# A change to a kernel

A Trainium2 kernel in raw Bass. Each change is traced through the code before it is run; then its result is given, and at the end why.

## The inputs

The reference program's inputs, by name, type and shape:

~~~text
L0_attn_x: float32 [4, 1024, 256]
L0_attn_mask: bool [512, 512]
L0_attn_Wq: float32 [256, 256]
L0_attn_Wk: float32 [256, 256]
L0_attn_Wv: float32 [256, 256]
L0_attn_Wout: float32 [256, 256]
L0_ffn_gate_w: float32 [10, 256]
L0_ffn_gate_b: float32 [10]
L0_ffn_expert_w: float32 [8, 256, 256]
L0_ffn_expert_b: float32 [8, 256]
L1_attn_Wq: float32 [256, 256]
L1_attn_Wk: float32 [16, 256]
L1_attn_Wv: float32 [16, 256]
L1_ffn_w_freq_real: float32 [256, 256]
L1_ffn_w_freq_imag: float32 [256, 256]
L1_ffn_bias: float32 [256]
~~~

## The kernel

This version passes the check below. Parts that the changes do not touch are left out, as marked.

~~~python
from contextlib import ExitStack
import numpy as np
import concourse.bass as bass
from concourse import mybir
F32 = mybir.dt.float32
BF16 = mybir.dt.bfloat16
U32 = mybir.dt.uint32
F32R = mybir.dt.float32r
ALU = mybir.AluOpType
ACT = mybir.ActivationFunctionType
AX = mybir.AxisListType
P = 128
B, S, D, H = 4, 1024, 256, 16
DH = D // H
KC = D // P
TILES = B * S // P
CHUNK = 4
CHUNKS = TILES // CHUNK
CT = CHUNK * P
HG = 4
GROUPS = B * H // HG
GF = HG * DH
HALVES = 2 * GROUPS
HQ = S // 2
KT = S // P
QT = HQ // P
PARTS = 2
Q_PARTS = (0, 0, 1)
K_PARTS = (0, 1, 0)
ROWS = len(Q_PARTS) * DH
ROW_TILE = 64
HPS = HG // 2
# ... lines 33 to 39 left out
def ge(engine, semaphore, value):
    if isinstance(value, int) and value <= 0:
        return
    engine.wait_ge(semaphore, value)
def ge_bare(engine, semaphore, value):
    if not isinstance(value, int):
# ... lines 46 to 48 left out
class Chain:
    def __init__(self, engine, semaphore):
        self.engine, self.semaphore, self.base, self.count = engine, semaphore, 0, 0
    def then(self, instruction, bare=False):
        instruction.then_inc(self.semaphore, 1)
        self.count += 1
        (ge_bare if bare else ge)(self.engine, self.semaphore, self.base + self.count)
def chunk_loop(engine, body, first, last=CHUNKS - 1, chain=None, per_chunk=0):
# ... lines 57 to 59 left out
    before = chain.count if chain else 0
    with engine.Fori(0, loops) as J:
        if chain:
            chain.base, chain.count = J * (2 * per_chunk), before
        body(J, lead)
        body(J, lead + 1)
        assert not chain or chain.count == before + 2 * per_chunk, (chain.count, before)
    if chain:
        chain.base = (loops - 1) * 2 * per_chunk
    for c in range(lead + 2 * loops, last + 1):
        body(0, c)
def on(J, u, by=0):
    return not isinstance(J, int) or 0 <= u + by < CHUNKS
class Memory:
    def __init__(self, nc, ctx):
        def sb(name, shape, dt=F32):
            return ctx.enter_context(nc.sbuf_tensor(name, shape, dt))
        self.x = sb("x_res", [P, TILES, D])
        self.z = sb("z_res", [P, GROUPS, KT, GF])
        self.v = sb("v_res", [P, GROUPS, KT, GF])
        self.mean = sb("mean_first", [P, TILES])
        self.rstd = sb("rstd_first", [P, TILES])
        self.q_stack = sb("q_stack", [P, 4, HPS, HQ], F32R)
        self.k_stack = sb("k_stack", [P, 2, HPS, S], F32R)
        self.v_group = sb("v_group", [P, 2, KT, HG, VW])
        self.scratch = sb("scratch", [P, SCRATCH])
        self.ident = sb("ident", [P, P])
        self.wout = sb("wout", [P, KC, D])
        self.wq1 = sb("wq1", [P, KC, D])
        self.wk1 = sb("wk1", [P, KC, DH])
        self.wv1 = sb("wv1", [P, KC, DH])
        self.gate_w = sb("gate_w_sb", [P, KC, GATES])
        self.gate_b = sb("gate_b_sb", [P, GATES])
        self.expert_w = sb("expert_w_sb", [P, KC, EXPERTS, D])
        self.expert_b = sb("expert_b_sb", [EXPERTS, D])
        self.index = sb("index_row", [P, EXPERTS])
        self.fold = sb("fold", [P, KC, D])
# ... lines 97 to 102 left out
        self.psum = ctx.enter_context(nc.psum_tensor("psum", [P, 8, 512], F32))
class Loads:
    def __init__(self, nc, ctx):
        def sem(name):
            return ctx.enter_context(nc.semaphore(name))
# ... lines 108 to 113 left out
def first_weights(nc, m, ctx):
    m.wq0, m.wk0, m.wv0 = (ctx.enter_context(nc.sbuf_tensor(name, [P, KC, D], F32)) for name in ("wq0", "wk0", "wv0"))
def chunked(w):
    return w.rearrange("(c p) n -> p c n", p=P)
def setup(nc, m, io, loads, ones_dram):
    with ExitStack() as ctx:
        block = ctx.enter_context(nc.Block())
        @block.sync
        def _(sp):
            for c in range(2):
                load_x(sp, m, io, c, loads.x_first[c])
            sp.wait_ge(loads.ones_set, 1)
            sp.dma_start(ones_dram, m.k_stack[ROWS:ROWS + PARTS, :, :, :].bitcast(F32).rearrange(
                "s g h t -> s (g h t)")).then_inc(loads.ones_stored, 16)
        @block.scalar
        def _(act):
            act.dma_start(m.ident[:, :], io["ident"]).then_inc(loads.projection, 16)
            for dst, name in ((m.wq0, "wq0"), (m.wk0, "wk0"), (m.wv0, "wv0")):
                act.dma_start(dst[:, :, :], chunked(io[name])).then_inc(loads.projection, 16)
            loads.n_projection = 16 * 4
        @block.vector
        def _(dve):
# ... lines 136 to 138 left out
            dve.memset(m.per_word[:, :], 1.0 / D)
            dve.memset(m.zeros[:, :], 0.0)
            dve.memset(m.minus_max[:, :, :], 0.0)
            dve.memset(m.k_stack[32:64, :, :, :].bitcast(F32), 1.0).then_inc(loads.ones_set, 1)
# ... lines 143 to 148 left out
def load_later_weights(sp, m, io, loads):
    rest = [(m.gate_b[:, :], io["gate_b"]),
            (m.index[:, :], io["index"]), (m.expert_b[:, :], io["expert_b"])]
    for dst, name in ((m.wout, "wout"), (m.wq1, "wq1"), (m.wk1, "wk1"), (m.wv1, "wv1"), (m.gate_w, "gate_w")):
        rest.append((dst[:, :, :], chunked(io[name])))
    experts = io["expert_w"].rearrange("e (c p) n -> p c e n", p=P)
    rest += [(m.expert_w[:, c, :, :], experts[:, c, :, :]) for c in range(KC)]
    for dst, src in rest:
        sp.dma_start(dst, src).then_inc(loads.rest, 16)
        loads.n_rest += 16
def load_filter(sp, m, io, loads):
    for dst, name in zip(dft_views(m), ("dft_cos", "dft_sin", "dft_minus_cos", "w_real", "w_imag")):
        sp.dma_start(dst, chunked(io[name])).then_inc(loads.dft, 16)
class Stacks:
    EARLY_HALVES = 2
    def __init__(self, nc, ctx, m, layer, q_dram, k_dram):
        self.m, self.shared, self.q_dram, self.k_dram = m, layer == 1, q_dram, k_dram
# ... lines 166 to 172 left out
    def load_q(self, sp, J, r):
        slot, qh = r % 4, r % 2
        src = self.of_group(self.q_dram, 2 * J + r // 2)[:, :, :, :, qh * HQ:(qh + 1) * HQ]
        for side in range(2):
            for j, part in enumerate(Q_PARTS):
                at = side * ROW_TILE + j * DH
                sp.dma_start(self.m.q_stack[at:at + DH, slot, :, :].bitcast(F32),
                             src[:, part, side, :, :]).then_inc(self.q_loaded[slot], 16)
    def load_k(self, sp, J, r):
        slot = r % 2
        if self.shared:
# ... lines 184 to 187 left out
        for side in range(2):
            for j, part in enumerate(K_PARTS):
                if self.shared:
                    one = src[:, part, :, :].to_broadcast([DH, HPS, S])
                else:
                    one = src[:, part, side, :, :]
                at = side * ROW_TILE + j * DH
                sp.dma_start(self.m.k_stack[at:at + DH, slot, :, :].bitcast(F32), one).then_inc(self.k_loaded[slot], 16)
def dft_views(m):
    flat = m.v[:, :, :, :].rearrange("p g t n -> p (g t n)")
    W = KC * D
    return [flat[:, i * W:(i + 1) * W].rearrange("p (c n) -> p c n", c=KC) for i in (10, 11, 12, 13, 14, 15, 13)]
def projection(nc, m, ctx, layer, stacks, io, loads=None, ones_dram=None):
    shared = layer == 1
    wq, wk, wv = (m.wq1, m.wk1, m.wv1) if shared else (m.wq0, m.wk0, m.wv0)
    KB = 1 if shared else KC
    KR = DH if shared else P
    VN = DH if shared else D
    XT_BANK, Q_BANK, K_BANK, V_BANK = 0, 2, 4, 6
    def sem(name):
        return ctx.enter_context(nc.semaphore(f"{name}_{layer}"))
# ... lines 209 to 218 left out
    W = CHUNK * D
    free = m.z[:, :, :, :].rearrange("p g t n -> p (g t n)")
    xln = [free[:, (4 + i) * W:(5 + i) * W].rearrange("p (t d) -> p t d", t=CHUNK) for i in range(2)]
    xt = [cut(i * W, W).rearrange("p (c t) -> p c t", c=KC) for i in range(2)]
    parts = [cut((2 + i * PARTS) * W, W * PARTS).bitcast(F32R).rearrange(
        "p (s c t) -> p s c t", s=PARTS, c=KC) for i in range(2)]
    bn = ctx.enter_context(nc.sbuf_tensor(f"bn_{layer}", [P, CHUNK, 6], F32))
    mv = ctx.enter_context(nc.sbuf_tensor(f"mv_{layer}", [P, 2, CHUNK, 2], F32))
    var = ctx.enter_context(nc.sbuf_tensor(f"var_{layer}", [P, CHUNK], F32))
    rstd = ctx.enter_context(nc.sbuf_tensor(f"rstd_{layer}", [P, 2, CHUNK], F32))
    dve_chain, pool_chain = Chain(nc.vector, dve_steps), Chain(nc.gpsimd, pool_steps)
    EARLY = 2 if shared else 0
    blocks, rows = (KC, KB), (P, KR)
    banks = (Q_BANK, K_BANK)
    def in_psum(i):
        return m.psum[0:rows[i], banks[i]:banks[i] + blocks[i], :]
    def at(J, u):
        return 2 * J + u, u % 2, J + u // 2, u % 2
    def sync(sp):
        def body(J, u):
            if not on(J, u):
                return
            c, _, b, qh = at(J, u)
            for i, dram in enumerate((stacks.q_dram, stacks.k_dram)):
                sp.wait_ge(low[i], c + 1)
                dst = dram[bass.ds(b, 1), :, :, qh * CT:(qh + 1) * CT]
                if i == 1 and shared:
                    sp.dma_start(dst.rearrange("o s r t -> r (o s) t"),
                                 parts[i][0:KR, :, 0, :].bitcast(F32)).then_inc(stored[i], 16)
                else:
                    sp.dma_start(dst.rearrange("o s (c r) t -> r (o s c) t", r=P),
                                 parts[i][:, :, :, :].rearrange("p s c t -> p (s c) t").bitcast(F32)).then_inc(stored[i], 16)
            if isinstance(c, int) and c == CHUNKS - 3:
# ... lines 252 to 255 left out
            if isinstance(c, int) and c == CHUNKS - 2:
                stacks.load_q(sp, 0, 1)
        if loads:
            for c in range(2, CHUNKS):
                load_x(sp, m, io, c, loads.x_rest)
            load_later_weights(sp, m, io, loads)
        if shared:
            for side in range(2):
                row = side * ROW_TILE + ROWS
# ... lines 265 to 267 left out
        if loads:
            sp.wait_ge(loads.rest, loads.n_rest)
            sp.wait_ge(loads.ones_stored, 16)
    def gpsimd(pool, part="rest"):
# ... lines 272 to 282 left out
        if loads:
# ... lines 284 to 286 left out
    def vector(dve, part="rest"):
        def body(J, u):
            c = 2 * J + u
            if on(J, u, 1):
# ... lines 291 to 297 left out
                if not shared:
                    dve.tensor_copy(m.mean[:, bass.ds((c + 1) * CHUNK, CHUNK)], mv[:, nxt, :, 0])
                    dve.tensor_copy(m.rstd[:, bass.ds((c + 1) * CHUNK, CHUNK)], rstd[:, nxt, :])
            if on(J, u, 2):
                if loads and isinstance(J, int):
                    sem, n = (loads.x_first[c + 2], 16) if c + 2 < 2 else (loads.x_rest, 16 * (CHUNKS - 2))
                    dve.wait_ge(sem, n)
                if loads and not isinstance(J, int):
                    dve.wait_ge(loads.x_rest, 16 * (CHUNKS - 2))
# ... lines 307 to 314 left out
            for i in range(2):
                r = slice(0, rows[i])
# ... lines 317 to 323 left out
    def scalar(act):
        def take_high(i, c):
            act.wait_ge(full[i], c + 1)
            ge(act, stored[i], 16 * c)
            r = slice(0, rows[i])
            act.copy(parts[i][r, 0, 0:blocks[i], :], in_psum(i)).then_inc(high[i], 1)
        def body(J, u):
            c, par, b, qh = at(J, u)
# ... lines 332 to 334 left out
            if on(J, u, 1):
                act.wait_ge(xt_full, c + 2)
                ge(act, v_full, c)
                act.copy(xt[(u + 1) % 2], m.psum[:, XT_BANK:XT_BANK + 2, :]).then_inc(xt_ready, 1)
# ... lines 339 to 341 left out
            v_new = m.psum[:, V_BANK:V_BANK + 2, :].rearrange("p b (t n) -> p (b t) n", n=D)
            if shared:
                dst = m.v[:, bass.ds(b * (GROUPS // B), 1), qh * CHUNK:(qh + 1) * CHUNK, 0:DH]
                act.copy(dst.rearrange("p o t n -> p (o t) n"), v_new[:, :, 0:DH]).then_inc(v_copied, 1)
                return
            for hg in range(GROUPS // B):
                dst = m.v[:, bass.ds(b * (GROUPS // B) + hg, 1), qh * CHUNK:(qh + 1) * CHUNK, :]
                ins = act.copy(dst.rearrange("p o t n -> p (o t) n"), v_new[:, :, hg * GF:(hg + 1) * GF])
            ins.then_inc(v_copied, 1)
        chunk_loop(act, body, -1)
    def tensor(pe):
        def body(J, u):
            c, par, _, _ = at(J, u)
            nxt = (u + 1) % 2
            if on(J, u):
                pe.wait_ge(xt_ready, c + 1)
                for i, w in enumerate((wq, wk)):
                    ge(pe, low[i], c)
                    for blk in range(blocks[i]):
                        for k in range(KC):
                            ins = pe.matmul(m.psum[0:rows[i], banks[i] + blk, :],
                                            w[:, k, blk * P:blk * P + rows[i]], xt[par][:, k, :],
                                            start=(k == 0), stop=(k == KC - 1))
                    ins.then_inc(full[i], 1)
            if on(J, u, 1):
                pe.wait_ge(xln_ready, c + 2)
                ge(pe, xt_ready, c + 1)
                for t in range(CHUNK):
                    for k in range(KC):
                        ins = pe.transpose(m.psum[:, XT_BANK + k, t * P:(t + 1) * P],
# ... lines 372 to 376 left out
            for t in range(CHUNK):
                for k in range(KC):
                    ins = pe.matmul(m.psum[:, V_BANK + t // 2, (t % 2) * D:(t % 2) * D + VN],
                                    xt[par][:, k, t * P:(t + 1) * P], wv[:, k, :],
                                    start=(k == 0), stop=(k == KC - 1))
            ins.then_inc(v_full, 1)
        if loads:
            pe.wait_ge(loads.projection, loads.n_projection)
        chunk_loop(pe, body, -1)
    def run():
        with nc.Block() as block:
            @block.gpsimd
            def _(pool):
                gpsimd(pool)
            @block.tensor
            def _(pe):
                tensor(pe)
            @block.scalar
            def _(act):
                scalar(act)
            @block.vector
            def _(dve):
                vector(dve)
            @block.sync
            def _(sp):
                sync(sp)
    return {"gpsimd": gpsimd, "vector": vector, "run": run}
def attention(nc, m, layer, stacks, nxt, max_dram, loads=None, io=None):
    shared = layer == 1
    S_BANK, ST_BANK, ST_BANKS, PV_BANK = 0, 4, 3, 7
    P_SLOTS = 4
    UNITS = HG * QT
    SIDE = UNITS // 2
    MAX_LOADS = 16 * 2 * PARTS
    HEAD_AT = (1, 3, 0, 2)
    with ExitStack() as ctx:
        def sem(name):
            return ctx.enter_context(nc.semaphore(f"{name}_{layer}"))
        q_loaded, k_loaded = stacks.q_loaded, stacks.k_loaded
        v_ready = sem("v_ready")
        item_full, item_done = sem("item_full"), sem("item_done")
        max_loaded = [sem(f"max_loaded{i}") for i in range(2)]
        st_full, exp_done, pv_done = sem("st_full"), sem("exp_done"), sem("pv_done")
        zt_ready = sem("zt_ready")
        dve_steps = sem("dve_steps_att")
        max_turned, max_high, max_split = sem("max_turned"), sem("max_high"), sem("max_split")
        max_stored = sem("max_stored")
        probs = [m.scratch[:, i * HG * HQ:(i + 1) * HG * HQ].rearrange("p (h q) -> p h q", h=HG)
                 for i in range(P_SLOTS)]
        off = P_SLOTS * HG * HQ
        zt = [m.scratch[:, off + i * HQ:off + (i + 1) * HQ] for i in range(2)]
# ... lines 428 to 437 stand in the diff
            left, right = pairs[which][i]
            if k == 0:
# ... lines 440 to 460 stand in the diff
                second = s < KT // 2
                half = n + 1 if second else n + 2
                if 0 <= half < HALVES:
                    out += [(s, "unit", SIDE * side + QT * second + s % QT) for side in range(2)]
                if s == 2 and 0 <= n - 1 < HALVES:
                    out.append((s, "out", None))
            return out
        FIRST, LAST = -2, HALVES
        FRONT_AT = {first + i: (c, i) for c, first in enumerate((8, 11, 16, 19, 24, 27)) for i in range(3)}
        LOOP_FROM, PER = 1, 4
        LOOPS = (HALVES - 2 - LOOP_FROM) // PER
        starts, k = {}, 0
        for n in range(FIRST, LAST + 1):
            starts[n] = k
            k += len(items(n))
        FULL = len(items(LOOP_FROM))
        def start_of(J, r, per=PER):
            return starts[r] if isinstance(J, int) else J * (per * FULL) + starts[r]
        def loop(engine, period, chain=None, per_period=0, per=PER):
            loops = LOOPS * PER // per
            for n in range(FIRST, LOOP_FROM):
                period(0, n)
            before = chain.count if chain else 0
            with engine.Fori(0, loops) as J:
                if chain:
                    chain.base, chain.count = J * (per * per_period), before
                for r in range(LOOP_FROM, LOOP_FROM + per):
                    period(J, r)
                assert not chain or chain.count == before + per * per_period
            if chain:
                chain.base = (loops - 1) * per * per_period
            for n in range(LOOP_FROM + per * loops, LAST + 1):
                period(0, n)
        def ring(J, r):
            base = start_of(J, r)
            shape = items(r)
            return [(s, kind, unit, base + i, (starts[r] + i) % 2) for i, (s, kind, unit) in enumerate(shape)]
        def out_at(r):
            return [i for i, it in enumerate(items(r)) if it[1] == "out"][0]
        block = ctx.enter_context(nc.Block())
        @block.sync
        def _(sp):
            def period(J, r):
                n = PER * J + r
                static = isinstance(J, int)
                ge(sp, st_full, n * KT * HG)
                if r == FIRST:
                    stacks.load_k(sp, 0, 1)
                    if shared:
                        nxt["sync"](sp, "bias")
                if loads and r == HALVES - 3:
                    sp.wait_ge(v_ready, GROUPS)
                    load_filter(sp, m, io, loads)
                if not static or stacks.EARLY_HALVES <= n + 3 < HALVES:
# ... lines 515 to 517 left out
                if not static or 0 <= n + 1 < HALVES:
# ... lines 519 to 523 left out
                    for side in (1, 0):
                        for part in range(PARTS):
                            row = side * ROW_TILE + ROWS + part
                            dst = m.q_stack[row:row + 1, (r + 1) % 4, :, :].bitcast(F32)
                            src = max_dram[par, part, :, :].rearrange("(b u) c -> u b c", u=BLOCK)
                            sp.dma_start(dst.rearrange("o h (t b c) -> o (h t) b c", t=QT, c=BLOCK),
                                         src[side * SIDE:(side + 1) * SIDE, :, :]).then_inc(max_loaded[par], 16)
# ... lines 531 to 534 left out
        def _(pool):
            def v_copy(J, g):
                if shared:
                    b = (2 * J + g) // (GROUPS // B)
                    src = m.v[:, bass.ds(b * (GROUPS // B), 1), :, 0:DH].rearrange("p o t (h d) -> p (o t) h d", h=1)
                    src = src.to_broadcast([P, KT, HG, DH])
                else:
                    src = m.v[:, bass.ds(2 * J + g, 1), :, :].rearrange("p o t (h d) -> p (o t) h d", h=HG)
                pool.tensor_copy(m.v_group[:, g % 2, :, :, 0:DH], src).then_inc(v_ready, 1)
            def period(J, r):
                n = PER * J + r
                static = isinstance(J, int)
                if r % 2 == 0 and (not static or (n >= 2 and n // 2 + 1 < GROUPS)):
                    pool.wait_ge(pv_done, n * KT)
                    v_copy(J, r // 2 + 1)
                if not static or 0 <= n + 1 < HALVES:
# ... lines 551 to 560 left out
            if not shared:
# ... lines 562 to 565 left out
            for n in range(FIRST, LAST + 1):
                period(0, n)
                if n not in FRONT_AT:
                    continue
                c, stage = FRONT_AT[n]
                if stage == 0:
                    done = GROUPS // B * 2 * (c // 2) + 2 * (GROUPS // B) - 1 + c % 2
                    pool.wait_ge(item_done, starts[done] + out_at(done) + 1)
                nxt["gpsimd"](pool, "front", c, stage)
            nxt["gpsimd"](pool, "early")
        @block.tensor
        def _(pe):
            def unit_half(J, unit, index, slot, half_r, kh):
                side, pair, t = unit // SIDE, unit // QT % HPS, unit % QT
                if kh == 0:
                    ge(pe, item_done, index - 1)
                if unit == 0 and kh == 0:
                    pe.wait_ge(q_loaded[half_r % 4], 96 * (J + half_r // 4 + 1))
                    pe.wait_ge(k_loaded[half_r // 2 % 2], 96 * (J + half_r // 4 + 1))
                rows = slice(side * ROW_TILE, side * ROW_TILE + ROWS)
                ins = pe.matmul(m.psum[:, S_BANK + 2 * slot + kh, :],
                                m.q_stack[rows, half_r % 4, pair, t * P:(t + 1) * P],
                                m.k_stack[rows, half_r // 2 % 2, pair, kh * 512:(kh + 1) * 512],
                                start=True, stop=True)
                if kh == 1:
                    ins.then_inc(item_full, 1)
            def out_item(J, r, index, slot, half_r):
                ge(pe, item_done, index - 1)
                pe.wait_ge(zt_ready, PER * J + r)
                for t in range(QT):
                    ins = pe.transpose(m.psum[:, S_BANK + 2 * slot, t * P:(t + 1) * P],
                                       zt[half_r % 2][:, t * P:(t + 1) * P], m.ident[:, :])
                ins.then_inc(item_full, 1)
            def pv(J, r, s):
                n = PER * J + r
                pe.wait_ge(exp_done, n * (KT * HG) + HG * (s + 1))
                if s == 0:
                    pe.wait_ge(v_ready, n // 2 + 1 if isinstance(J, int) else 2 * J + r // 2 + 1)
                    ge(pe, zt_ready, n)
                for h in range(HG):
                    ins = pe.matmul(m.psum[h * VW:(h + 1) * VW, PV_BANK, :], m.v_group[:, r // 2 % 2, s, h, :],
                                    probs[s % P_SLOTS][:, h, :], start=(s == 0), stop=(s == KT - 1),
                                    tile_position=(0, h * VW))
                ins.then_inc(pv_done, 1)
            def st(J, r, s, at):
                n = PER * J + r
                i, h = s * HG + at, HEAD_AT[at]
                if shared and r == 0 and i == 0:
# ... lines 614 to 623 stand in the diff
                for _, _, unit, index, slot in units:
                    for kh in range(2):
                        unit_half(J, unit, index, slot, half_r, kh)
            def keep_busy(r, s, side, kh):
                if r == HALVES - 2 and s == KT // 2 and side == 0 and kh == 0:
# ... lines 629 to 635 stand in the diff
                todo = ring(J, r)
                for s in range(KT):
                    here = [x for x in todo if x[0] == s]
                    half_r = r + 1 if s < KT // 2 else r + 2
                    units = [x for x in here if x[1] == "unit"]
                    if not on:
                        fill(J, r, s, units, half_r)
                    for side in range(2 if on else 0):
                        for kh in range(2):
# ... lines 645 to 650 stand in the diff
                    if s >= 1 and on:
# ... lines 652 to 660 stand in the diff
                    if not shared and r == HALVES - 1 and s == 4:
                        assert starts[r] % 2 == 0
                        pe.wait_ge(item_done, starts[r] + 1)
                        nxt["tensor"](pe, "turn")
                    if not shared and r == HALVES - 1 and s == 6:
                        nxt["tensor"](pe, "product")
            loop(pe, period)
        @block.scalar
        def _(act):
            TURNS = 2
            def take_out(J, r):
                n = TURNS * J + r
                act.wait_ge(pv_done, n * KT)
                if not (isinstance(J, int) and n - 3 < 0):
                    act.wait_ge(item_done, start_of(J, r, TURNS) - 2 * FULL + out_at(LOOP_FROM) + 1
                                if not isinstance(J, int) else starts[n - 2] + out_at(n - 2) + 1)
                act.copy(zt[(r - 1) % 2], m.psum[:, PV_BANK, :]).then_inc(zt_ready, 1)
            def period(J, r):
                n = TURNS * J + r
                if not 0 <= r < HALVES:
                    if r == HALVES:
                        take_out(J, r)
                        if not shared:
                            nxt["scalar"](act, "x1")
                    return
                for s in range(KT):
                    ge(act, pv_done, n * KT + s - P_SLOTS + 1)
# ... lines 688 to 705 stand in the diff
            chain = Chain(dve, dve_steps)
            def period(J, r):
                if not shared and r == HALVES:
                    nxt["vector"](dve, "early")
                for s, kind, unit, index, slot in ring(J, r):
                    banks = m.psum[:, S_BANK + 2 * slot:S_BANK + 2 * slot + 2, :]
                    dve.wait_ge(item_full, index + 1)
                    if kind == "unit":
                        par = (r + 1 if s < KT // 2 else r + 2) % 2
                        n = PER * J + r
                        dve.tensor_reduce(m.minus_max[:, par, unit:unit + 1], banks, AX.XY, ALU.max,
                                          negate=True).then_inc(item_done, 1)
                        if unit == UNITS - 1:
                            dve.wait_ge(item_done, index + 1)
                            ge(dve, max_split, n)
                            dve.transpose(turned[:, par, :], m.minus_max[:, par, :]).then_inc(max_turned, 1)
                    else:
                        sums = banks[:, 0, :].rearrange("p (g w) -> p g w", w=VW)
                        par = (r - 1) % 2
                        chain.then(dve.reciprocal(inverse[:, par, :], sums[:, :, DH]))
                        qh = (r - 1) % 2
                        g = 2 * J + (r - 1) // 2
                        dst = m.z[:, bass.ds(g, 1), qh * QT:(qh + 1) * QT, :].rearrange(
                            "p o t (h d) -> p (o t h) d", d=DH)
                        inv = inverse[:, par, :].rearrange("p (g o) -> p g o", o=1).to_broadcast([P, UNITS, DH])
                        dve.tensor_tensor(dst, sums[:, :, 0:DH], inv, ALU.mult).then_inc(item_done, 1)
                if shared and r == HALVES - 1:
                    dve.wait_ge(item_done, starts[r] + out_at(r) + 1)
                    nxt["vector"](dve, "early")
            loop(dve, period, chain, 1)
def mixture(nc, m, ctx):
    ZT_BANK, U_BANK, XT_BANK, GATE_BANK, E_BANK = 0, 1, 2, 3, 4
    PAIRS = TILES // 2
    SETS = EXPERTS // 2
    W = 2 * D
    NEXT_AT = {PAIRS - 2: -2, PAIRS - 1: -1}
    GATE_STEP = 16
    def sem(name):
        return ctx.enter_context(nc.semaphore(f"mix_{name}"))
    zs_ready, zt_full, zt_ready, u_full, u_ready = (
        sem("zs_ready"), sem("zt_full"), sem("zt_ready"), sem("u_full"), sem("u_ready"))
    u_stats, u_rstd, x1_stats, x1_rstd = sem("u_stats"), sem("u_rstd"), sem("x1_stats"), sem("x1_rstd")
    xln_ready, xt_full, xt_ready = sem("xln_ready"), sem("xt_full"), sem("xt_ready")
    gate_full, shifted, exps_ready, weights_ready = (
        sem("gate_full"), sem("shifted"), sem("exps_ready"), sem("weights_ready"))
    wt_full, wt_ready, bias_full, bias_ready = sem("wt_full"), sem("wt_ready"), sem("bias_full"), sem("bias_ready")
    set_full, added = sem("set_full"), sem("added")
# ... lines 753 to 759 left out
    def by_chunk(memory, start):
        return memory[:, start * W:(start + 1) * W].rearrange("p (c t q) -> p c t q", c=KC, t=2)
    free = m.v[:, :, :, :].rearrange("p g t n -> p (g t n)")
    w_high = m.k_stack[:, :, :, :].rearrange("p g h t -> p (g h t)").rearrange("p (c e n) -> p c e n", c=KC, e=EXPERTS)
    w_low = m.q_stack[:, :, :, :].rearrange("p i h q -> p (i h q)").rearrange("p (c e n) -> p c e n", c=KC, e=EXPERTS)
# ... lines 765 to 775 left out
    def sb(name, shape):
# ... lines 777 to 779 left out
        assert used[0] <= W, name
        names = "abc"[:len(shape) - 1]
        return ap.rearrange(f"p ({' '.join(names)}) -> p {' '.join(names)}", **dict(zip(names, shape[1:])))
# ... lines 783 to 790 left out
    where = sb("where", [P, 2, 8]).bitcast(U32)
# ... lines 792 to 801 left out
    def loop(engine, body, first, chain=None, per_pair=0):
# ... lines 803 to 805 left out
        before = chain.count if chain else 0
        with engine.Fori(lead // 2, lead // 2 + loops) as J:
            if chain:
                chain.base, chain.count = (J - lead // 2) * (2 * per_pair), before
            body(J, 0)
            body(J, 1)
            assert not chain or chain.count == before + 2 * per_pair, (chain.count, before)
# ... lines 813 to 816 left out
    def on(J, r, by):
        return not isinstance(J, int) or 0 <= r + by < PAIRS
    def gpsimd(pool, part="rest", follow=None):
        def take_rstd(k, stats, ready, count):
            pool.wait_ge(stats, count)
            ge(pool, ready, count - 1)
# ... lines 823 to 826 left out
        def body(J, r):
# ... lines 828 to 830 left out
            if on(J, r, 3):
                pair = p + 3
                b, qt = pair // (KT // 2), pair % (KT // 2) * 2
# ... lines 834 to 846 left out
            if on(J, r, -1):
                pool.wait_ge(y_normal, p)
                last = m.x[:, bass.ds(2 * (p - 1), 2), :]
                pool.tensor_tensor(last, last, yn, ALU.add).then_inc(y_added, 1)
            if isinstance(J, int) and p in NEXT_AT:
# ... lines 852 to 857 left out
    def tensor(pe, part="rest"):
        def experts(p, par, sets):
            for s in sets:
                for t in range(2):
                    if not isinstance(p, int) or SETS * p + s >= 2:
# ... lines 863 to 865 left out
                    dst = m.psum[:, E_BANK + use_bank(s, t), :]
                    for k in range(KC):
                        w = [part[:, k, 2 * s:2 * s + 2, :].rearrange("p e n -> p (e n)") for part in (w_high, w_low)]
                        pe.matmul(dst, x_high[par][:, k, t, :], w[0], start=(k == 0), stop=False)
                        pe.matmul(dst, x_high[par][:, k, t, :], w[1], start=False, stop=False)
                        ins = pe.matmul(dst, x_low[par][:, k, t, :], w[0], start=False, stop=(k == KC - 1))
                    ins.then_inc(set_full, 1)
        def turn(bank, src):
            for k in range(KC):
                for t in range(2):
                    ins = pe.transpose(m.psum[:, bank, (2 * k + t) * P:(2 * k + t + 1) * P],
# ... lines 877 to 882 left out
        def product_u(p, par):
            pe.wait_ge(zt_ready, p + 3)
            ge(pe, u_ready, p + 2)
            for t in range(2):
                for k in range(KC):
                    ins = pe.matmul(m.psum[:, U_BANK, t * D:(t + 1) * D], zt[par][:, k, t, :], m.wout[:, k, :],
                                    start=(k == 0), stop=(k == KC - 1))
            ins.then_inc(u_full, 1)
        def body(J, r):
# ... lines 892 to 894 left out
            first = isinstance(J, int) and p == 0
            if on(J, r, 0):
                pe.wait_ge(wt_ready, p + 1)
                pe.wait_ge(low_ready, p + 1)
                for t in range(2):
                    ins = pe.matmul(m.psum[:, XT_BANK, t * D:(t + 1) * D], wt[:, par, t, :], m.expert_b[:, :],
# ... lines 901 to 912 left out
            if on(J, r, 1):
                pe.wait_ge(xt_ready, p + 2)
                ge(pe, wt_ready, p + 1)
                for t in range(2):
                    for k in range(KC):
                        ins = pe.matmul(m.psum[:, GATE_BANK, t * GATE_STEP:t * GATE_STEP + GATES],
                                        xt[nxt][:, k, t, :], m.gate_w[:, k, :], start=(k == 0), stop=(k == KC - 1))
# ... lines 920 to 922 left out
            if isinstance(J, int) and p == -1:
                pe.wait_ge(w_split, KC)
# ... lines 925 to 927 left out
            if on(J, r, 1):
                pe.wait_ge(weights_ready, p + 2)
                for t in range(2):
                    ins = pe.transpose(m.psum[0:EXPERTS, GATE_BANK, (1 + t) * P:(2 + t) * P], weights[:, nxt, t, :],
# ... lines 932 to 935 left out
        elif part == "product":
# ... lines 937 to 941 left out
    def scalar(act, part="rest"):
        def normalise(k, out, src):
            for t in range(2):
                ins = act.activation(out[:, t, :], src(t), ACT.Identity, scale=rstd[k][:, t:t + 1],
# ... lines 946 to 949 left out
        def first_norm(p):
            ge_bare(act, u_ready, p + 2)
            for t in range(2):
                tile = 2 * p + 4 + t
                ins = act.activation(first_ln[:, t, :], x_tile(tile), ACT.Identity,
                                     scale=m.rstd[:, bass.ds(tile, 1)], bias=m.mean[:, bass.ds(tile, 1)])
            ins.then_inc(first_normal, 1)
        def copy_zt(p, par):
            act.wait_ge(zt_full, p + 3)
            ge(act, u_full, p + 1)
            act.copy(flat(zt[par]), m.psum[:, ZT_BANK, :]).then_inc(zt_ready, 1)
# ... lines 961 to 968 left out
        def body(J, r):
            p, par, nxt = 2 * J + r, r % 2, (r + 1) % 2
            if on(J, r, 0):
                act.wait_ge(bias_full, p + 1)
                ge(act, added, 4 * SETS * (p - 1))
                act.copy(flat(y_bias[par]), m.psum[:, XT_BANK, :]).then_inc(bias_ready, 1)
# ... lines 975 to 978 left out
            if on(J, r, 1):
                act.wait_ge(xt_full, p + 2)
                ge(act, set_full, 2 * SETS * p)
                act.copy(flat(x_high[nxt]), m.psum[:, XT_BANK, :])
                act.copy(flat(xt[nxt]), m.psum[:, XT_BANK, :]).then_inc(xt_ready, 1)
# ... lines 984 to 987 left out
            if on(J, r, 1):
                act.wait_ge(shifted, p + 2)
                act.activation(exps[:, :, :], below[:, :, :], ACT.Exp).then_inc(exps_ready, 1)
            if on(J, r, 2):
                u_norm(p)
            if on(J, r, 1):
                act.wait_ge(wt_full, p + 2)
                ge(act, bias_full, p)
                act.copy(wt[:, nxt, :, :].rearrange("e t q -> e (t q)"),
                         m.psum[0:EXPERTS, GATE_BANK, P:3 * P]).then_inc(wt_ready, 1)
            if on(J, r, 2):
                x1_norm(p, par)
        if part == "weights":
            for k in range(KC):
                act.copy(w_high[:, k, :, :], m.expert_w[:, k, :, :]).then_inc(w_rounded, 1)
        elif part == "turned":
# ... lines 1004 to 1006 left out
        elif part == "u":
            u_norm(-2)
        elif part == "x1":
# ... lines 1010 to 1012 left out
    def vector(dve, part="rest", follow=None):
# ... lines 1014 to 1021 left out
        def gate_logits(p):
            dve.wait_ge(gate_full, p + 2)
            new = m.psum[:, GATE_BANK, 0:2 * GATE_STEP].rearrange("p (t n) -> p t n", t=2)[:, :, 0:GATES]
# ... lines 1025 to 1030 left out
            dve.max_index(where[:, 0, :], top_logits[:, 0, :], logits[:, 0, :])
            step(dve.max_index(where[:, 1, :], top_logits[:, 1, :], logits[:, 1, :]))
            step(dve.tensor_copy(index[:, :, :], where[:, :, 0:2]))
# ... lines 1034 to 1050 left out
        def add_experts(p, par, sets):
            for s in sets:
# ... lines 1053 to 1056 left out
                for half in range(2):
                    for t in range(2):
# ... lines 1059 to 1065 left out
                        dve.scalar_tensor_tensor(
                            out=y[par][:, t, :], in0=m.psum[:, E_BANK + use_bank(s, t), half * D:(half + 1) * D],
                            scalar=weights[:, par, t, 2 * s + half:2 * s + half + 1],
                            in1=start[:, t, :], op0=ALU.mult, op1=ALU.add).then_inc(added, 1)
        def split_low(p, nxt):
            dve.wait_ge(xt_ready, p + 2)
            dve.tensor_tensor(flat(x_low[nxt]), m.psum[:, XT_BANK, :], flat(x_high[nxt]).bitcast(F32),
                              ALU.subtract).then_inc(low_ready, 1)
        def body(J, r):
            p, par, nxt = 2 * J + r, r % 2, (r + 1) % 2
            now, ahead = on(J, r, 0), on(J, r, 2)
            if isinstance(J, int) and p in NEXT_AT:
# ... lines 1078 to 1080 left out
            if ahead:
                dve.wait_ge(first_normal, p + 3)
                dve.wait_ge(u_full, p + 3)
                new = m.psum[:, U_BANK, :].rearrange("p (t d) -> p t d", t=2)
# ... lines 1085 to 1105 left out
        if part == "early":
# ... lines 1107 to 1109 left out
            for k in range(KC):
# ... lines 1111 to 1130 left out
def spectral(nc, m, ctx, io, out):
    XT_BANK, Y_BANK = 0, 4
# ... lines 1133 to 1135 left out
    def sem(name):
        return ctx.enter_context(nc.semaphore(f"spec_{name}"))
# ... lines 1138 to 1144 left out
    W = CHUNK * D
# ... lines 1146 to 1149 left out
    SLOT = KT * GF
    free = m.v[:, :, :, :].rearrange("p g t n -> p (g t n)")
    dead = m.z[:, :, :, :].rearrange("p g t n -> p (g t n)")
    at = {0: free[:, 0:W], 1: free[:, 2 * SLOT:2 * SLOT + W], 6: free[:, 6 * SLOT:6 * SLOT + W],
          7: free[:, 8 * SLOT:8 * SLOT + W]}
    at.update({c: dead[:, (c - 2) * W:(c - 1) * W] for c in range(2, FRONTS)})
    xln = [tiles(at[c]) for c in range(CHUNKS)]
# ... lines 1157 to 1160 left out
    xt = [m.scratch[:, (2 + i) * W:(3 + i) * W].rearrange("p (c t) -> p c t", c=KC) for i in range(2)]
    def sb(name, shape, dt=F32):
        return ctx.enter_context(nc.sbuf_tensor(f"spec_{name}", shape, dt))
# ... lines 1164 to 1170 left out
    bias = sb("bias", [LOW_ROW + 1, D])
    bias_parts = sb("bias_parts", [LOW_ROW + 1, D], F32R)
# ... lines 1173 to 1178 left out
    def gpsimd(pool, part="rest", c=None, stage=None):
# ... lines 1180 to 1182 left out
        def total(src):
# ... lines 1184 to 1187 left out
            while width:
                left, right = first[:, :, 0:width], first[:, :, width:2 * width]
                then(pool.tensor_tensor(left, left, right, ALU.add))
                width //= 2
            return first[:, :, 0]
        def centre(dst, src):
            then(pool.tensor_tensor(front_mean[:, :], total(src), m.per_word[:, :], ALU.mult))
            then(pool.tensor_tensor(dst, src, per_token(front_mean[:, :]), ALU.subtract))
# ... lines 1196 to 1202 left out
        def front(c, stage):
# ... lines 1204 to 1207 left out
            elif stage == 1:
# ... lines 1209 to 1215 left out
        def take_rstd(k, par, stats, ready, count):
            pool.wait_ge(stats, count)
            ge(pool, ready, count - 1)
# ... lines 1219 to 1221 left out
            last = pool.tensor_tensor(rstd[k][:, par, :], var[k][:, :], m.minus_half[:, :], ALU.pow)
            if k == 2:
                then(last)
                ge(pool, y_normal, count - 2)
                last = pool.tensor_tensor(shift[:, par, :], minus_mean[:, :], rstd[k][:, par, :], ALU.mult)
            last.then_inc(ready, 1)
        def y_part(c):
            take_rstd(2, c % 2, y_stats, y_rstd, c + 1)
        if part == "bias":
# ... lines 1231 to 1233 left out
            none = m.zeros[0:LOW_ROW + 1, :].rearrange("p (o n) -> p o n", o=1).to_broadcast(
                [LOW_ROW + 1, D // BLOCK, BLOCK])
            then(pool.tensor_tensor(bias_parts[:, :].rearrange("p (o n) -> p o n", n=BLOCK),
                                    bias[:, :].rearrange("p (o n) -> p o n", n=BLOCK), none, ALU.add))
            low = slice(LOW_ROW, LOW_ROW + 1)
            then(pool.tensor_tensor(bias_parts[low, :], bias[low, :], bias_parts[low, :].bitcast(F32), ALU.subtract))
        elif part == "front":
            front(c, stage)
        elif part == "early":
# ... lines 1243 to 1250 left out
    def tensor(pe):
        def turn(c):
# ... lines 1253 to 1257 left out
            for t in range(CHUNK):
                for k in range(KC):
                    ins = pe.transpose(m.psum[:, XT_BANK + 2 * (c % 2) + k, t * P:(t + 1) * P],
                                       xln[c][:, t, k * P:(k + 1) * P], m.ident[:, :])
            ins.then_inc(xt_full, 1)
        def product(c):
            ge(pe, y_normal, c - 1)
            pe.wait_ge(xt_ready, c + 1)
            for t in range(CHUNK):
                dst = m.psum[:, Y_BANK + 2 * (c % 2) + t // 2, (t % 2) * D:(t % 2 + 1) * D]
                pe.matmul(dst, ones[:, :], bias_parts[:, :], start=True, stop=False)
                for k in range(KC):
                    ins = pe.matmul(dst, xt[c % 2][:, k, t * P:(t + 1) * P], m.fold[:, k, :],
                                    start=False, stop=(k == KC - 1))
# ... lines 1272 to 1277 left out
    def scalar(act):
        def copy_xt(c):
            act.wait_ge(xt_full, c + 1)
            ge(act, y_full, c - 1)
            act.copy(xt[c % 2], m.psum[:, XT_BANK + 2 * (c % 2):XT_BANK + 2 * (c % 2) + 2, :]).then_inc(xt_ready, 1)
        def y_norm(c):
            act.wait_ge(y_rstd, c + 1)
            ge(act, res_ready, c - 1)
            bank = Y_BANK + 2 * (c % 2)
            for t in range(CHUNK):
                ins = act.activation(yn[c % 2][:, t, :], m.psum[:, bank + t // 2, (t % 2) * D:(t % 2 + 1) * D],
                                     ACT.Identity, scale=rstd[2][:, c % 2, t:t + 1], bias=shift[:, c % 2, t:t + 1])
# ... lines 1290 to 1296 left out
    def vector(dve, part="rest"):
# ... lines 1298 to 1320 left out
        def y_part(c):
            dve.wait_ge(y_full, c + 1)
            bank = Y_BANK + 2 * (c % 2)
            statistics(2, c % 2, lambda t: m.psum[:, bank + t // 2, (t % 2) * D:(t % 2 + 1) * D], y_stats)
# ... lines 1325 to 1370 left out
def build(nc, io, out):
    q_dram = [nc.dram_tensor(f"q_parts{i}", [B, PARTS, D, S], F32).ap() for i in range(2)]
    k_dram = [nc.dram_tensor("k_parts0", [B, PARTS, D, S], F32).ap(),
# ... lines 1374 to 1376 left out
    with ExitStack() as ctx:
        m = Memory(nc, ctx)
        loads = Loads(nc, ctx)
        stacks = [Stacks(nc, ctx, m, layer, q_dram[layer], k_dram[layer]) for layer in range(2)]
        with ExitStack() as phase_ctx:
            first_weights(nc, m, phase_ctx)
            setup(nc, m, io, loads, ones_dram)
            projection(nc, m, phase_ctx, 0, stacks[0], io, loads)["run"]()
        with ExitStack() as phase_ctx:
            experts = mixture(nc, m, phase_ctx)
            attention(nc, m, 0, stacks[0], experts, max_dram, loads, io)
# ... lines 1388 to 1390 left out
        with ExitStack() as phase_ctx:
            last = spectral(nc, m, phase_ctx, io, out)
            attention(nc, m, 1, stacks[1], last, max_dram)
            last["run"]()
def constants():
    n = np.arange(D)
    angle = 2.0 * np.pi * (np.outer(n, n) % D) / D
    return {
        "dft_cos": np.cos(angle).astype(np.float32),
        "dft_sin": np.sin(angle).astype(np.float32),
        "dft_minus_cos": (-np.cos(angle)).astype(np.float32),
# ... lines 1402 to 1404 left out
def kernel(L0_attn_x, L0_attn_mask, L0_attn_Wq, L0_attn_Wk, L0_attn_Wv, L0_attn_Wout, L0_ffn_gate_w, L0_ffn_gate_b,
# ... lines 1406 to 1409 left out
    arrays = {
        "x": np.reshape(L0_attn_x, (B * S, D)),
# ... lines 1412 to 1415 left out
        "w_real": L1_ffn_w_freq_real, "w_imag": L1_ffn_w_freq_imag,
        "bias": np.reshape(L1_ffn_bias, (1, D)),
# ... lines 1418 to 1421 left out
    for name, a in arrays.items():
        a = np.ascontiguousarray(a)
        feed[f"in_{name}"] = a
        io[name] = nc.dram_tensor(f"in_{name}", a.shape, mybir.dt.from_np(a.dtype), kind="ExternalInput").ap()
    out = nc.dram_tensor("out", (B * S, D), F32, kind="ExternalOutput").ap()
    build(nc, io, out)
    result = run_bass_kernel_spmd(nc, [feed], core_ids=[0])
    return np.reshape(result.results[0]["out"], (B, S, D))
~~~

## The check

Each version is built for the chip and then run in the instruction-level simulator with its race detector on. The run must end, and the outputs must be finite and agree with the reference within bounds. A version can fail by a data race, a semaphore race, a deadlock, NaN or inf, wrong values, a read of memory that it has not written, or a refusal by the build. The simulator fills memory that was never written with NaN and refuses most reads of bytes that still belong to an earlier tile.

## Change 1, to the kernel above

~~~diff
--- before.py
+++ after.py
@@ -428,10 +428,9 @@
         turned = ctx.enter_context(nc.sbuf_tensor(f"turned_{layer}", [P, 2, BLOCK], F32))
         max_parts = ctx.enter_context(nc.sbuf_tensor(f"max_parts_{layer}", [P, 2, PARTS, BLOCK], F32R))
         inverse = ctx.enter_context(nc.sbuf_tensor(f"inverse_{layer}", [P, 2, UNITS], F32))
-        transforms, scaled, folded = sem("transforms"), sem("scaled"), sem("folded")
-        if loads:
-            cos, sin, minus_cos, w_real, w_imag, a_t, nb_t = dft_views(m)
-            FOLD_BANKS = (S_BANK + 2, S_BANK + 3, S_BANK + 2)
+        transforms, folded = sem("transforms"), sem("folded")
+        cos, sin, minus_cos, w_real, w_imag, a_t, nb_t = dft_views(m)
+        FOLD_BANKS = (S_BANK + 2, S_BANK + 3, S_BANK + 2)
         def fold_step(pe, k):
             which, j, i, kc = k // 8, k // 4 % 2, k // 2 % 2, k % 2
             pairs = (((w_real, cos), (w_imag, sin)), ((w_real, sin), (w_imag, minus_cos)), ((a_t, cos), (nb_t, sin)))
@@ -440,21 +439,24 @@
                 pe.wait_ge(loads.dft, loads.n_dft)
                 pe.wait_ge(item_done, starts[HALVES - 1])
             if k == 16:
-                pe.wait_ge(scaled, 2)
+                pe.wait_ge(item_done, starts[HALVES - 1])
             ins = pe.matmul(m.psum[:, FOLD_BANKS[which], j * D:(j + 1) * D], left[:, kc, j * P:(j + 1) * P],
                             right[:, kc, :], start=(i == 0 and kc == 0), stop=(i == 1 and kc == KC - 1))
             if k % 8 == 7:
-                ins.then_inc(transforms, 1)
+                ins.then_inc(transforms if which < 2 else folded, 1)
+        DRAIN = [(HALVES - 2, s) for s in range(KT // 2, KT)] + [(HALVES - 1, s) for s in range(KT)]
         FOLDS, at = {}, 0
-        for where, count in zip([(HALVES - 2, s) for s in range(KT // 2, KT)] + [(HALVES - 1, s) for s in range(KT)],
-                                (2, 2, 2, 2, 2, 2, 2, 2, 0, 3, 3, 2)):
-            FOLDS[where] = range(at, at + count)
+        for where, count in zip(DRAIN, (1, 2, 1, 2, 1, 2, 1, 2, 1, 1, 1, 1) if loads else (0, 1, 1, 1, 1, 1, 1, 1, 1, 0, 0, 0)):
+            FOLDS[where] = range(at + (0 if loads else 16), at + count + (0 if loads else 16))
             at += count
         def fold_copy(act, i):
             dst, scale = ((a_t, 1.0 / D), (nb_t, 1.0 / D), (m.fold[:, :, :], 1.0))[i]
-            act.wait_ge(transforms, i + 1)
-            act.activation(dst, m.psum[:, FOLD_BANKS[i], :].rearrange("p (c n) -> p c n", c=KC), ACT.Copy,
-                           scale=scale).then_inc(scaled if i < 2 else folded, 1)
+            act.wait_ge(folded if i == 2 else transforms, 1 if i == 2 else i + 1)
+            act.activation(dst, m.psum[:, FOLD_BANKS[i], :].rearrange("p (c n) -> p c n", c=KC), ACT.Copy, scale=scale)
+        SPREAD = (S_BANK + 1, ST_BANK + 1, ST_BANK + 2, ST_BANK)
+        def st_ring(r, i):
+            late = (r - (HALVES - 2)) * KT * HG + i - KT * HG // 2 if r >= HALVES - 2 else -1
+            return (SPREAD[late % 4], 4) if late >= 0 else (ST_BANK + i % ST_BANKS, ST_BANKS)
         def items(n):
             out = []
             for s in range(KT):
@@ -614,10 +616,13 @@
                     pe.wait_ge(stacks.ones_loaded, 32)
                 if i == 0:
                     pe.wait_ge(max_loaded[r % 2], MAX_LOADS * (2 * J + r // 2 + 1))
-                last = i - ST_BANKS if i >= ST_BANKS else {0: -2, 1: -1, 2: -3}[i]
+                bank, depth = st_ring(r, i)
+                last = i - depth if i >= depth or depth > ST_BANKS else {0: -2, 1: -1, 2: -3}[i]
+                if r == HALVES - 2 and i == KT * HG // 2:
+                    pe.wait_ge(item_done, starts[HALVES - 1] - 1)
                 ge(pe, exp_done, n * (KT * HG) + last + 1)
                 rows = slice(h % 2 * ROW_TILE, h % 2 * ROW_TILE + ROWS + PARTS)
-                pe.matmul(m.psum[:, ST_BANK + i % ST_BANKS, :],
+                pe.matmul(m.psum[:, bank, :],
                           m.k_stack[rows, r // 2 % 2, h // 2, s * P:(s + 1) * P],
                           m.q_stack[rows, r % 4, h // 2, :], start=True, stop=True).then_inc(st_full, 1)
             def fill(J, r, s, units, half_r):
@@ -629,7 +634,7 @@
                     assert starts[HALVES - 1] % 2 == 0
                     pe.wait_ge(item_done, starts[HALVES - 1])
                 rows = slice(side * ROW_TILE, side * ROW_TILE + ROWS)
-                pe.matmul(m.psum[:, S_BANK + 2 + side, :], m.q_stack[rows, r % 4, 0, 0:P],
+                pe.matmul(m.psum[:, S_BANK + 3 * side, :], m.q_stack[rows, r % 4, 0, 0:P],
                           m.k_stack[rows, r // 2 % 2, 0, kh * 512:(kh + 1) * 512], start=True, stop=True)
             def period(J, r):
                 on = 0 <= r < HALVES
@@ -645,6 +650,8 @@
                             if units:
                                 _, _, unit, index, slot = units[side]
                                 unit_half(J, unit, index, slot, half_r, kh)
+                            elif kh == 0 and side < len(FOLDS[r, s]):
+                                fold_step(pe, FOLDS[r, s][side])
                             elif not loads:
                                 keep_busy(r, s, side, kh)
                             st(J, r, s, 2 * side + kh)
@@ -652,9 +659,6 @@
                         pv(J, r, s - 1)
                     if s == 0 and 0 <= r - 1 < HALVES:
                         pv(J, r - 1, KT - 1)
-                    if loads and isinstance(J, int):
-                        for k in FOLDS.get((r, s), ()):
-                            fold_step(pe, k)
                     for _, kind, unit, index, slot in here:
                         if kind == "out":
                             out_item(J, r, index, slot, r - 1)
@@ -688,18 +692,20 @@
                     for at, h in enumerate(HEAD_AT):
                         i = s * HG + at
                         act.wait_ge(st_full, n * (KT * HG) + i + 1)
-                        act.activation(probs[s % P_SLOTS][:, h, :], m.psum[:, ST_BANK + i % ST_BANKS, :], ACT.Exp,
+                        act.activation(probs[s % P_SLOTS][:, h, :], m.psum[:, st_ring(r, i)[0], :], ACT.Exp,
                                        scale=SCALE).then_inc(exp_done, 1)
                         if s == 1 and at == 0 and r - 1 >= 0:
                             take_out(J, r)
-                    if loads and r == HALVES - 1 and s in (0, 4):
-                        fold_copy(act, s // 4)
+                    if loads and r == HALVES - 1 and s == 2:
+                        fold_copy(act, 0)
+                    if shared and r == HALVES - 1 and s == 6:
+                        fold_copy(act, 2)
                     if not shared and r == HALVES - 1 and s == 5:
                         nxt["scalar"](act, "turned")
                 if not shared and r == HALVES - 1:
                     nxt["scalar"](act, "u")
                     nxt["scalar"](act, "weights")
-                    fold_copy(act, 2)
+                    fold_copy(act, 1)
             loop(act, period, per=TURNS)
         @block.vector
         def _(dve):
~~~

### Trace

1. The hunks, in order:
   - Semaphore `scaled` goes. `dft_views(m)` and `FOLD_BANKS` (2, 3, 2) now exist in both layers.
   - `fold_step` at k == 16 waits on `item_done`. Increments split between `transforms` and `folded`.
   - `FOLDS` is re-counted: 16 steps in layer 0, and 8 (k = 16..23) in layer 1.
   - `fold_copy` loses its increment.
   - New `st_ring` sends late score tiles round banks 1, 5, 6, 4.
   - `st` takes bank and depth from it, with one added `item_done` wait.
   - `keep_busy` moves from banks 2, 3 to banks 0, 3.
   - Fold steps move into the side/kh loop, in place of filler.
   - ACT reads the `st_ring` bank. Copies 0 and 1 run in layer 0, copy 2 in layer 1.

2. Constants. GROUPS = 16, HALVES = 32, KT = 8, HG = 4. Item slot 0 is banks 0 and 1, slot 1 is banks 2 and 3, and scores used 4, 5, 6. PV is bank 7. By `items`, period 30 has units only for s < 4. Period 31 has one item, "out" at s = 2 with index starts[31]. Period 32 has one "out", index starts[31] + 1. `assert starts[HALVES - 1] % 2 == 0` gives slot 0 (bank 0) for the first and slot 1 (bank 2) for the second.

3. Fold counts. Layer 0: 1+2+1+2+1+2+1+2+1+1+1+1 = 16. The running sum reaches 9 at (31, 0), so k = 7 is issued at (31, 0) (sums 1, 3, 4, 6, 7, 9). ACT takes `fold_copy(act, 0)` after s = 2 of period 31 with `transforms` >= 1, which PE supplies without needing that copy. k = 15 is at (31, 7), and copy 1 follows the loop with `transforms` >= 2. Layer 1: eight ones, k = 16..23 ending at (31, 4), and copy 2 after s = 6 waits `folded` >= 1. With kh == 0 at most two steps fit per s, and the largest count is 2. The counts close, and no cycle appears.

4. Does a fold in bank 2 or 3 meet an item? k = 0 waits `item_done >= starts[HALVES - 1]`, so all units are reduced. The period 32 "out" in bank 2 comes after `zt_ready` 32, which ACT's `take_out` gives after it has issued copy 0 (layer 0) or copy 2 (layer 1). ACT is strict FIFO by the Trainium skill on TensorE. No fault is found here from the printed lines.

5. Does `nb_t` overwrite live data? It aliases `w_real` (slice 13). Copy 1 waits for `transforms` 2, after the last read of `w_real` (k < 16). Layer 1 reads slices 10, 11, 15, 13 of `m.v`. The layer 1 projection writes groups 0, 4, 8, 12 and `spectral`, in its `at`, uses slices 0 to 3 and 6 to 9. Mixture's temporaries lie in left-out lines, so that part stays undecided.

6. The score ring at the changeover. At r = 30, i = 16, late = 0, so bank 1. The added wait is `item_done >= starts[31] - 1`, that is, all but the last item of period 30. The last item has slot 1, since starts[31] is even, so its index is odd. Slot 0's last unit is done, and bank 1 is free. i = 17 goes to bank 5, whose former user was i = 13 (13 % 3 = 1); depth 4 waits for exp of i = 13. i = 18 goes to 6, former user 14, and i = 19 goes to 4, former user 15. Both are covered by depth 4. In period 31, i = 0 has late = 16, bank 1, last = -4, former user i = 28 of period 30: covered. The ring itself is sound.

7. Who else writes bank 1 in layer 0 during the drain? `mixture` has `ZT_BANK, U_BANK = 0, 1`. The period body still calls `nxt["tensor"](pe, "turn")` at r = 31, s = 4 and `nxt["tensor"](pe, "product")` at s = 6. `product_u` writes `m.psum[:, U_BANK, ...]`, bank 1, after `zt_ready` from ACT's "turned", issued after s = 5.
   - At s = 6, i = 24 has late = 40, 40 % 4 = 0, bank 1. PE issues this score tile, then the product into the same bank. ACT reads i = 24 with Exp in its s = 6, after "turned". The printed waits of `product_u` are `zt_ready` and `u_ready`, and neither covers exp of i = 24.
   - The body of the "product" part is left out, but a wait there ahead of the product could not cover the next event.

8. At s = 7, i = 28 has late = 44, bank 1 again. `st` waits only for exp of i = 24, then writes the whole 512-column bank over the u product. `u_full` was incremented by the product. The u statistics are taken by DVE, called through `nxt["vector"](dve, "early")` at r == 32, and ACT's "u" follows. Nothing makes the i = 28 matmul wait for those reads, and `u_full` does not order them after i = 28. Formerly scores stayed in 4..6, so bank 1 was exclusive to u. This is an unordered write against a read on one bank, and u's values are also lost.

9. Layer 1 filler. `keep_busy` side 0 now writes `S_BANK + 3 * side` = bank 0. For s = 3 of period 31, kh = 0 side 0 is a fold step, but kh = 1 side 0 is `keep_busy` to bank 0. The "out" transposes at s = 2 put the sums into bank 0, and DVE reads them by `reciprocal` and then `tensor_tensor`, incrementing `item_done` to starts[31] + 1. `keep_busy` waits only at r = 30, s = 4. Could `st` cover it? It waits on `exp_done`, and ACT's `take_out` for period 31 waits on the period 29 item. PE next waits for index starts[31] in nothing before this write. The filler may overwrite the sums while DVE reads them: a second unordered pair, also a same-bank conflict of the kind the Trainium skill on PSUM warns of.

10. Weighing. Fold order, ring depth and counts hold. Two shared banks do not: bank 1 in layer 0 between late scores and the u product, and bank 0 in layer 1 between filler and the attention sums. The layer 0 one is met first and is present on every schedule. Wrong values would follow, but the race detector should report the unordered accesses before any output comparison. The forecast is a data race on PSUM.

Verdict before the run: it fails with a data race (chance of passing: 4 in 100).

### Result

The version failed with a data race.

~~~text
PsumBankConflict: PSUM bank conflict (core 0): PE WRITE(psum) and the earlier Activation READ(psum) both use PSUM bank 1, partitions 0-31, and nothing orders them: the earlier instruction is Activation instruction #1112 and engine PE is only synchronized with Activation instructions through #1111.
Prior Instruction I-3640 : ACT Activation wait:S[st_full_0]>=1017 out=[dt.float32@scratch_set+4608:[[9216, 128], [1, 512]]] in=[dt.float32@psum_set+512:[[4096, 128], [1, 512]], 0, 0.25, 0] func=ActivationFunctionType.Exp  update:S[exp_done_0]++1
Current Instruction I-2992 :  PE Matmult wait:S[mix_zt_ready]>=1 out=[dt.float32@psum_set+512:[[4096, 128], [1, 256]]] in=[dt.float32@wout_set:[[512, 128], [1, 256]], dt.float32@v_res_set+2048:[[8192, 128], [1, 128]]] start_tensor_calc=True stop_tensor_calc=False tile_size=(128, 128) tile_position=(0, 0) 
~~~

## Trying a fix

Step 7 found it. `S[st_full_0]>=1017` is tile 24 of period 31 (31*32+25), read by Exp from bank 1; `S[mix_zt_ready]>=1` marks `product_u`. The product must follow every exponential, including step 8's tile 28. Step 9's filler needs `item_done` for its sums.

~~~diff
--- before.py
+++ after.py
@@ -634,4 +634,6 @@
                     assert starts[HALVES - 1] % 2 == 0
                     pe.wait_ge(item_done, starts[HALVES - 1])
+                if r == HALVES - 1 and s == 3 and side == 0 and kh == 1:
+                    pe.wait_ge(item_done, starts[r] + 1)
                 rows = slice(side * ROW_TILE, side * ROW_TILE + ROWS)
                 pe.matmul(m.psum[:, S_BANK + 3 * side, :], m.q_stack[rows, r % 4, 0, 0:P],
@@ -667,5 +669,5 @@
                         pe.wait_ge(item_done, starts[r] + 1)
                         nxt["tensor"](pe, "turn")
-                    if not shared and r == HALVES - 1 and s == 6:
+                    if not shared and r == HALVES and s == 0:
                         nxt["tensor"](pe, "product")
             loop(pe, period)
~~~

In period 32, `pv(J, r - 1, KT - 1)` waits for all 1024 exponentials before the product writes bank 1, and no later score overwrites u. ACT's "turned" comes earlier, so no printed cycle appears. The layer 1 filler waits until bank 0's sums are read. The main risk is hidden: mixture temporaries may overwrite `a_t` or `nb_t`, now kept until layer 1, and the left-out body of "product" is unseen. Chance of passing: 74 in 100.

The patched version passed the check.

The run confirms that both hunks together pass in the simulator; the patched version was not run on a chip. The patch cures the bank 1 fault. "Every exponential" is too wide: tile 28 is bank 1's last, so `exp_done` of 1021 would do. The product is now issued after period 31's last scores instead of before them. It could also stay in period 31, after s = 7's scores, with that wait. The filler's wait was not tested alone.

## Why change 1 failed

The deciding rule, in the message and in the Trainium skill on PSUM, is that two engines' accesses to one bank and quadrant must be ordered. Before the change no wait was needed here, because the scores and `U_BANK` never shared a bank. A chip would be exposed to a collision or overwritten scores (not run).

The trace in hindsight. The forecast was right. Step 7 decided it and named the reported pair.

Step 3 is false in "k = 7 is issued at (31, 0)": the sums are 7 at (31, 0) and 9 at (31, 1), so k = 7 falls at (31, 1). The conclusion stands.

Step 9's `keep_busy` race is real in the code, but no run reported it. At r = 30, s = 4 the filler itself is safe: `FOLDS` is empty there in layer 1, so the side 0, kh 0 call runs first and waits for `item_done` of `starts[HALVES - 1]` before it writes bank 0. In the patched version the first side 0 filler after the "out" transposes, at period 31, s = 3, kh 1, waits for `item_done` of `starts[r] + 1`, which orders it and those after it behind DVE's reads.

Step 5 left `nb_t` open on left-out mixture lines. The patched version keeps those views and passes, so the simulator settles it there.

To carry over. When a score ring is widened into PSUM banks that attention has finished with, list every access to those banks in the next phase's parts called inside the same loop, and find what orders each against the ring's reads and writes.
